# A change to a kernel

A Trainium2 kernel in raw Bass. Each change is traced through the code before it is run; then its result is given, and at the end why.

## The inputs

The reference program's inputs, by name, type and shape:

~~~text
x: float32 [64, 64, 256]
ctx_2048: float32 [64, 64, 256]
L0_xattn_q_w: float32 [256, 2048]
L0_xattn_q_b: float32 [2048]
L0_xattn_k_w: float32 [256, 2048]
L0_xattn_k_b: float32 [2048]
L0_xattn_v_w: float32 [256, 2048]
L0_xattn_v_b: float32 [2048]
L0_xattn_ki_w: float32 [256, 2048]
L0_xattn_ki_b: float32 [2048]
L0_xattn_vi_w: float32 [256, 2048]
L0_xattn_vi_b: float32 [2048]
L0_xattn_o_w: float32 [2048, 256]
L0_xattn_o_b: float32 [256]
L0_xattn_nq_s: float32 [2048]
L0_xattn_nkt_s: float32 [2048]
L0_xattn_nki_s: float32 [2048]
L0_ffn_ln_w: float32 [256]
L0_ffn_ln_b: float32 [256]
L0_ffn_W1: float32 [1024, 256]
L0_ffn_b1: float32 [1024]
L0_ffn_W2: float32 [256, 1024]
L0_ffn_b2: float32 [256]
~~~

## The kernel

This version passes the check below. Parts that the changes do not touch are left out, as marked.

~~~python
from contextlib import ExitStack
import concourse.bass as bass
from concourse import mybir
F32 = mybir.dt.float32
F16 = mybir.dt.float16
BF16 = mybir.dt.bfloat16
I32 = mybir.dt.int32
ALU = mybir.AluOpType
ACT = mybir.ActivationFunctionType
AX_X = mybir.AxisListType.X
P = 128
SEQ = 64
DIM = 256
KC = DIM // P
HEADS = 16
HEAD = 128
INNER = HEADS * HEAD
FF = 4 * DIM
FC = FF // P
TILE = 512
BLOCKS = TILE // P
QUAD = 4
GROUP = 32
# ... lines 24 to 29 left out
class Item:
    def __init__(self, value, first=None, last=None):
        self.value = value
        self.first = value if first is None else first
        self.last = self.first if last is None else last
    def __add__(self, k):
        return Item(self.value + k, self.first + k, self.last + k)
    def exists(self, total):
        inside = 0 <= self.first < total
        assert inside == (0 <= self.last < total), "a loop's turns have the same pieces of work"
        return inside
def passes(high_a, low_a, high_b, low_b):
    return ((high_a, high_b), (high_a, low_b), (low_a, high_b))
def build(nc, x, ctx_in, q_w, q_b, ki_w, ki_b, vi_w, vi_b, o_w, o_b, nq_s, nki_s,
# ... lines 44 to 48 left out
    n_blocks = tokens // P
# ... lines 50 to 54 left out
    with ExitStack() as keep:
        def sb(name, shape, dt, stack=keep):
            return stack.enter_context(nc.sbuf_tensor(name, shape, dt))
        def sem(name, stack=keep):
            return stack.enter_context(nc.semaphore(name))
# ... lines 60 to 67 left out
        gram_row = sb("gram_row", [P, 2 * DIM], F32)
        gram_const = sb("gram_const", [P, 2], F32)
        vecs = sb("vecs", [P, 5 * HEADS], F32)
        out_bias = sb("out_bias", [P, DIM], F32)
        b1_row = sb("b1_row", [P, FF], F32)
        b2_row = sb("b2_row", [P, DIM], F32)
        lnw_row = sb("lnw_row", [P, DIM], F32)
        lnb_row = sb("lnb_row", [P, DIM], F32)
        ident = sb("ident", [P, P], F32)
        ident_b = sb("ident_b", [P, P], BF16)
        ident_h = sb("ident_h", [P, P], F16)
        same_batch = sb("same_batch", [P, P], F32)
        spread = sb("spread", [P, 2, P], F32)
        diag_of = sb("diag_of", [P, SEQ], F32)
        minus_half = sb("minus_half", [P, 2], F32)
        bank = [keep.enter_context(nc.psum_tensor(f"bank{i}", [P, 512], F32)) for i in range(8)]
# ... lines 84 to 95 left out
def setup(nc, k):
    bank = k["bank"]
    ident, ident_b, vecs = k["ident"], k["ident_b"], k["vecs"]
    with ExitStack() as ctx:
        def sb(name, shape, dt):
            return ctx.enter_context(nc.sbuf_tensor(name, shape, dt))
        def sem(name):
            return ctx.enter_context(nc.semaphore(name))
        names = ["k", "q", "v", "o"]
        raw = {n: sb(f"raw_{n}", [P, KC * INNER], F32) for n in names}
# ... lines 106 to 108 left out
        w2_raw = sb("w2_raw", [P, KC * FF], F32)
        amax, expo, add, top = (sb(n, [P, FC * DIM // GROUP], F32) for n in ("amax", "expo", "add", "top"))
        nq_row = sb("nq_row", [P, INNER], F32)
        nk_row = sb("nk_row", [P, INNER], F32)
        vec_rows = sb("vec_rows", [5 * HEADS, HEAD], F32)
        wT = sb("wT", [P, HEADS, DIM + 1], F32)
        ob_row = sb("ob_row", [P, DIM], F32)
        corner = sb("corner", [P, P], F32)
        cols = sb("cols", [P, KC], F32)
        diag = sb("diag", [P, DIM], F32)
        squares = sb("squares", [P, 2 * HEADS], F32)
        square_sum = sb("square_sum", [P, 2], F32)
        ones = sb("ones", [P, P], F32)
        w_q = nk_row[:].bitcast(BF16)
        w1_q, w2_q = w_q[:, 0:FC * DIM], w_q[:, FC * DIM:2 * FC * DIM]
        loaded = {n: sem(f"loaded_{n}") for n in names}
        w1_loaded, w2_loaded = sem("w1_loaded"), sem("w2_loaded")
        vec_loaded, rows_loaded, norms_loaded = sem("vec_loaded"), sem("rows_loaded"), sem("norms_loaded")
        masks, ones_set = sem("masks"), sem("ones_set")
        vecs_mm, vecs_ready, bias_column = sem("vecs_mm"), sem("vecs_ready"), sem("bias_column")
        squared = sem("squared")
# ... lines 130 to 132 left out
        const_mm, obias_mm, obias_out = sem("const_mm"), sem("obias_mm"), sem("obias_out")
        column_out, diag_out, row_mm, row_out = sem("column_out"), sem("diag_out"), sem("row_mm"), sem("row_out")
        split_hi, split_lo = sem("split_hi"), sem("split_lo")
        scaled = sem("scaled")
        quant = sem("quant")
        ff_turned, ff_out = sem("ff_turned"), sem("ff_out")
        sources = {"k": "ki_w", "q": "q_w", "v": "vi_w", "o": "o_w"}
        n_turns = HEADS // 2
# ... lines 141 to 148 stand in the diff
                def load(n):
                    width = INNER if n != "o" else DIM
# ... lines 151 to 156 stand in the diff
                load("v")
# ... lines 158 to 173 stand in the diff
                    for t in range(1, n_turns, 2):
                        act.wait_ge(turned, order * n_turns + t + 1)
                        act.activation(wT[:, 2 * t:2 * t + 2, 0:DIM], bank[t % 2][:].rearrange("p (h n) -> p h n", h=2),
                                       ACT.Identity).then_inc(turned_odd, 1)
                def gram_high(order, g):
                    act.wait_ge(corner_mm, order + 1)
                    for c in range(KC):
                        act.activation(k["gram_h"][:, g, c, :], gram_banks[order][c][:, 0:DIM],
                                       ACT.Identity).then_inc(gram_hi, 1)
                turned_evacuation(0)
# ... lines 184 to 191 stand in the diff
                high_parts("k")
                gram_high(1, 0)
                for t in range(4):
                    act.wait_ge(ff_turned, t + 1)
                    src = bank[t % 2][:].bitcast(BF16)
                    dst = k["w1T"][:, t, :] if t < 2 else k["w2T"][:, 4 * (t - 2):4 * (t - 1), :].rearrange("p k n -> p (k n)")
                    act.activation(dst, src, ACT.Identity).then_inc(ff_out, 1)
            @block.gpsimd
            def _(pool):
                for t in (k["minus_half"], ident, k["same_batch"]):
                    pool.memset(t[:], -0.5 if t is k["minus_half"] else 0.0).then_inc(ones_set, 1)
                pool.memset(k["spread"][:], 0.0).then_inc(ones_set, 1)
                pool.memset(k["diag_of"][:], 0.0).then_inc(ones_set, 1)
                pool.memset(ones[:], 1.0).then_inc(ones_set, 1)
# ... lines 206 to 209 left out
                pool.tensor_copy(ident_b[:], ident[:]).then_inc(masks, 1)
                pool.tensor_copy(k["ident_h"][:], ident[:]).then_inc(masks, 1)
                for b in range(2):
                    rows = slice(b * SEQ, (b + 1) * SEQ)
                    pool.wait_ge(masks, 3 + 4 * b)
                    pool.memset(k["same_batch"][rows, rows], 1.0).then_inc(masks, 1)
                    pool.tensor_copy(k["diag_of"][rows, :], ident[rows, rows]).then_inc(masks, 1)
                    pool.tensor_copy(k["spread"][rows, b, 0:SEQ], ident[rows, rows]).then_inc(masks, 1)
                    pool.tensor_copy(k["spread"][rows, b, SEQ:P], ident[rows, rows]).then_inc(masks, 1)
                pool.wait_ge(masks, 11)
# ... lines 220 to 235 stand in the diff
                        dve.tensor_copy(wT[:, 2 * t:2 * t + 2, 0:DIM],
                                        bank[t % 2][:].rearrange("p (h n) -> p h n", h=2)).then_inc(turned_even, 1)
                def to_diagonal(i, sources, factor):
                    if i >= 1:
                        dve.wait_ge(row_mm, i)
                    for c, src in enumerate(sources):
                        dve.tensor_copy(cols[:, c:c + 1], src).then_inc(column_out, 1)
                    dve.wait_ge(column_out, KC * (i + 1))
# ... lines 244 to 254 stand in the diff
                                          ALU.subtract).then_inc(gram_lo, 1)
# ... lines 256 to 262 stand in the diff
                    dve.tensor_reduce(amax[:], grouped(w[:]), AX_X, ALU.max, apply_absolute_value=True).then_inc(quant, 1)
                    quantise_constants(dve, quant, base + 1, amax[:], expo[:], add[:], top[:])
                    dve.wait_ge(quant, base + 4)
                    dve.tensor_tensor(grouped(w[:]), grouped(w[:]), per_group(add[:]), ALU.add).then_inc(quant, 1)
                    dve.wait_ge(quant, base + 5)
                    dve.tensor_tensor(grouped(w[:]), grouped(w[:]), per_group(add[:]), ALU.subtract).then_inc(quant, 1)
# ... lines 269 to 296 stand in the diff
            def _(pe):
                def row_from_diagonal(i):
# ... lines 299 to 312 stand in the diff
                        if done >= 1:
                            pe.wait_ge(turned_even if t % 2 == 0 else turned_odd, done)
                        for h in range(2):
                            for c in range(KC):
                                mm = pe.transpose(bank[t % 2][:, (2 * h + c) * P:(2 * h + c + 1) * P],
# ... lines 318 to 323 stand in the diff
                    for c in range(KC):
                        for h in range(HEADS):
# ... lines 326 to 343 stand in the diff
                    pe.wait_ge(quant, QSTEPS * (t // 2 + 1))
                    dst = bank[t % 2][:].bitcast(BF16)
                    for i in range(8):
                        if t < 2:
                            src = w1_q[:, i * DIM + t * P:i * DIM + (t + 1) * P]
                        else:
                            kk, a = 4 * (t - 2) + i // 2, i % 2
                            src = w2_q[:, a * FF + kk * P:a * FF + (kk + 1) * P]
                        mm = pe.transpose(dst[:, i * P:(i + 1) * P], src, ident_b[:])
                    mm.then_inc(ff_turned, 1)
def main(nc, k):
    (wq_h, wq_l, wk_h, wk_l, wv_h, wv_l, wo_h, wo_l) = (k[n] for n in (
        "wq_h", "wq_l", "wk_h", "wk_l", "wv_h", "wv_l", "wo_h", "wo_l"))
    w1T, w2T, gram_h, gram_l, gram_row, gram_const = (k[n] for n in (
        "w1T", "w2T", "gram_h", "gram_l", "gram_row", "gram_const"))
    vecs, out_bias, b1_row, b2_row, lnw_row, lnb_row = (k[n] for n in (
        "vecs", "out_bias", "b1_row", "b2_row", "lnw_row", "lnb_row"))
    ident, ident_b, ident_h, same_batch, spread, diag_of, minus_half = (k[n] for n in (
        "ident", "ident_b", "ident_h", "same_batch", "spread", "diag_of", "minus_half"))
    x_rows, c_rows, out_rows = k["x_rows"], k["c_rows"], k["out_rows"]
    n_blocks, n_heads, n_pairs, n_tiles = k["n_blocks"], k["n_heads"], k["n_pairs"], k["n_tiles"]
    bank_s, bank_t, bank_prep, bank_ff = k["bank"][4:]
    with ExitStack() as ctx:
        def sb(name, shape, dt):
            return ctx.enter_context(nc.sbuf_tensor(name, shape, dt))
        def sem(name):
# ... lines 370 to 375 stand in the diff
        c_in = sb("c_in", [P, 2, DIM], F32)
        xn = sb("xn", [P, 2, DIM], F32)
        ln_stats, ln_mv, ln_rstd = sb("ln_stats", [P, 6], F32), sb("ln_mv", [P, 2], F32), sb("ln_rstd", [P, 1], F32)
        waiter = sb("waiter", [P, 1], F32)
        gy = sb("gy", [P, 2 * DIM], F32)
        ssq, ms, rms = sb("ssq", [P, 2], F32), sb("ms", [P, 2], F32), sb("rms", [P, 2], F32)
        rk_diag, f_block = sb("rk_diag", [P, SEQ], F32), sb("f_block", [P, SEQ], F32)
        factors = sb("factors", [P, 2 * TILE], F32)
        q_h, q_l = sb("q_h", [P, 2, 8, P], F16), sb("q_l", [P, 2, 8, P], F16)
# ... lines 385 to 391 left out
        p_T = sb("p_T", [P, 2, 2, 2, BLOCKS, 2, SEQ], F16)
# ... lines 393 to 411 left out
        zeroed = sem("zeroed")
        x_moved, c_moved = sem("x_moved"), sem("c_moved")
        x_in, c_arr, stored = [sem("x_in0"), sem("x_in1")], [sem("c_in0"), sem("c_in1")], [sem("st0"), sem("st1")]
# ... lines 415 to 419 left out
        xc_mm, gy_mm, fb_mm, fs_mm = (sem(n) for n in ("xc_mm", "gy_mm", "fb_mm", "fs_mm"))
        xc_hi, xc_lo = sem("xc_hi"), sem("xc_lo")
        ln_step, ln_pow, xn_done = sem("ln_step"), sem("ln_pow"), sem("xn_done")
        xres = sem("xres")
        gy_step, rms_pow, diag_done, fb_done, fs_done = (sem(n) for n in ("gy_step", "rms_pow", "diag_done", "fb_done", "fs_done"))
# ... lines 425 to 430 left out
        LN_STEPS, GY_STEPS, FA_STEPS, FA2_STEPS, FQ_STEPS, GQ_STEPS, OUT_STEPS = 3, 5, 3, 3, 4, 4, 2
        def at_tile(turn, per, k):
            return Item(turn.value * per + k, turn.first * per + k, turn.last * per + k)
        def block_of(turn, u, ahead):
            u += ahead
            return at_tile(turn, BLOCKS, u), turn + u // BLOCKS, u % BLOCKS
# ... lines 437 to 440 left out
        def need(eng, semaphore, item, total, per=1, step=None):
            if item.exists(total):
                eng.wait_ge(semaphore, item.value * per + (per if step is None else step))
        def half_count(b, u):
            return b.value * 8 + (16 - 8 * u)
        def prob_halves(parity_, i):
            rows = slice(i * SEQ, (i + 1) * SEQ)
            src = bank_t[rows, :].bitcast(F16).rearrange("p (m q) -> p m q", q=SEQ)
# ... lines 449 to 451 left out
        def move(eng, copy, dst, src, turn, chunk0, done):
            if turn.exists(n_tiles):
                need(eng, xc_lo, at_tile(turn, BLOCKS, BLOCKS - 1), n_blocks)
                copy(dst[:, :, chunk0:chunk0 + KC, :], src[:, :, chunk0:chunk0 + KC, :]).then_inc(done, 1)
        def turns(eng, body):
            for lo, hi in ((0, 1), (1, 2), (2, 3), (3, n_tiles - 2), (n_tiles - 2, n_tiles - 1), (n_tiles - 1, n_tiles)):
                if hi - lo == 1:
                    body(Item(lo))
                else:
                    with eng.Fori(lo, hi) as i:
                        body(Item(i, lo, hi - 1))
            for t in range(n_tiles, n_tiles + 2):
                body(Item(t))
        with nc.Block() as block:
            @block.sync
            def _(sp):
# ... lines 468 to 477 stand in the diff
                def body(turn):
                    for u in range(BLOCKS):
                        load(*block_of(turn, u, 6))
                        b, _, v = block_of(turn, u, -8)
                        if b.exists(n_blocks):
                            need(sp, y_done, b, n_blocks)
                            sp.dma_start(out_rows[bass.ds(b.value * P, P), :], y_out[:, v % 2, :]).then_inc(stored[v % 2], 16)
                turns(sp, body)
                for u in range(2):
                    sp.wait_ge(stored[u], 16 * (n_blocks // 2))
            @block.tensor
            def _(pe):
                def project(dst, w_h, w_l, j, chunk0):
                    for c in range(KC):
                        cols = slice(c * INNER + j * HEAD, c * INNER + (j + 1) * HEAD)
                        for i, (w, t) in enumerate(passes(w_h, w_l, xc_h, xc_l)):
                            mm = pe.matmul(dst[:], w[:, cols], tile_chunk(t, chunk0 + c),
# ... lines 495 to 533 left out
                def head_values(n, pair, quad_end, bank_a, u, s):
# ... lines 535 to 539 left out
                    for b in range(BLOCKS):
                        for i, (v, p) in enumerate(passes(v_h, v_l, 0, 1)):
                            mm = pe.matmul(bank_a[:, b * P:(b + 1) * P], v[:, u, b, s * HEAD:(s + 1) * HEAD],
                                           p_T[:, s // 2, p, s % 2, b, :, :], start=i == 0, stop=i == 2)
                    mm.then_inc(av_mm, 1)
                def out_block(n, quad_end, bank_o, quad, s):
# ... lines 546 to 550 left out
                    for h in range(QUAD):
                        head = QUAD * quad + h
                        for i, (a, w) in enumerate(passes(a_h, a_l, wo_h, wo_l)):
                            mm = pe.matmul(bank_o[:, 0:DIM], a[:, quad % 2, h, s * P:(s + 1) * P],
                                           w[:, head * DIM:(head + 1) * DIM],
                                           start=h == 0 and i == 0, stop=h == QUAD - 1 and i == 2)
                    mm.then_inc(o_mm, 1)
                def turn_probs(pair):
# ... lines 559 to 561 left out
                    need(pe, p_out, pair + -1, n_pairs, 2)
                    turned = bank_t[:].bitcast(F16).rearrange("p (i h b q) -> p i h b q", i=2, h=2, b=BLOCKS)
                    for i, part in enumerate((probs_h, probs_l)):
# ... lines 565 to 598 stand in the diff
                    if b.exists(n_blocks):
                        need(pe, fq_done, b, n_blocks)
                        need(pe, up_done, b + -1, n_blocks, 2)
                        need(pe, out_step, b + -2, n_blocks, OUT_STEPS, 1)
                        dst = bank_ff[:].bitcast(BF16)
                        for c in range(KC):
                            mm = pe.transpose(dst[:, c * P:(c + 1) * P], h_q[:, c * P:(c + 1) * P], ident_b[:])
                        mm.then_inc(ft1_mm, 1)
                def ff_up(b, half):
                    if b.exists(n_blocks):
# ... lines 609 to 611 left out
                        for c in range(KC):
                            mm = pe.matmul(bank_ff[:], h_T[:, c * P:(c + 1) * P], w1T[:, c, half * 512:(half + 1) * 512],
                                           start=c == 0, stop=c == KC - 1)
                        mm.then_inc(fl1_mm, 1)
                def ff_turn_mid(b):
                    if b.exists(n_blocks):
# ... lines 618 to 620 left out
                        dst = bank_ff[:].bitcast(BF16)
                        for c in range(FC):
                            mm = pe.transpose(dst[:, c * P:(c + 1) * P], g_q[:, c * P:(c + 1) * P], ident_b[:])
                        mm.then_inc(ft2_mm, 1)
                def ff_down(b):
                    if b.exists(n_blocks):
                        need(pe, gT_done, b, n_blocks)
                        for c in range(FC):
                            mm = pe.matmul(bank_ff[:, 0:DIM], g_T[:, c * P:(c + 1) * P], w2T[:, c, :],
                                           start=c == 0, stop=c == FC - 1)
                        mm.then_inc(fl2_mm, 1)
                def body(turn):
                    for j in range(HEADS):
# ... lines 634 to 647 left out
                        if s == 0:
                            turn_inputs(ahead, u)
                            ff_up(fresh + -1, 0)
                        if s == 1:
                            gram_block(ahead, u)
                            ff_up(fresh + -1, 1)
                        if s == 2:
                            ff_turn_mid(fresh + -2)
                        if s == 3:
                            key_factors(ahead)
# ... lines 658 to 671 stand in the diff
                def turned_out(j, i):
                    dst, src = prob_halves(((j - 3) // 2) % 2, i)
                    act.activation(dst, src, ACT.Identity).then_inc(p_out, 1)
                def body(turn):
                    for j in range(HEADS):
                        u, s = j // QUAD, j % QUAD
                        n = at_tile(turn, HEADS, j)
                        fresh = block_of(turn, u, -6)[0]
                        if n.exists(n_heads):
                            need(act, q_mm, n, n_heads)
                            half = slice((j % 2) * SEQ, (j % 2 + 1) * SEQ)
                            act.activation(q_h[:, j % 2, :, half], product_bank(j, "q")[:].rearrange("p (b t) -> p b t", t=SEQ),
                                           ACT.Identity, bias=vecs[:, j:j + 1]).then_inc(q_hi, 1)
# ... lines 685 to 703 left out
                        if s == 0 and b.exists(n_blocks):
                            need(act, ft1_mm, b, n_blocks)
                            act.activation(h_T[:], bank_ff[:].bitcast(BF16)[:, 0:DIM], ACT.Identity).then_inc(hT_done, 1)
# ... lines 707 to 716 left out
                        if s == 0:
                            inputs_high(turn, block_of(turn, u, 4)[0], u)
                        b = fresh + -2
                        if s == 2 and b.exists(n_blocks):
                            need(act, ft2_mm, b, n_blocks)
                            act.activation(g_T[:], bank_ff[:].bitcast(BF16), ACT.Identity).then_inc(gT_done, 1)
                        pair = at_tile(turn, 8, (j - 3) // 2)
# ... lines 724 to 740 stand in the diff
                def by_batch(ap):
                    return ap[:].rearrange("p (b t) -> p b t", t=SEQ)
                def over_keys(ap):
                    return ap[:].unsqueeze(2).to_broadcast([P, 8, SEQ])
                def inverse_root(dst, src, cols):
                    return pool.tensor_tensor(dst, src, minus_half[:, 0:cols], ALU.pow)
                def ln_power(b):
                    if b.exists(n_blocks):
                        need(pool, ln_step, b, n_blocks, LN_STEPS)
                        inverse_root(ln_rstd[:], ln_mv[:, 1:2], 1).then_inc(ln_pow, 1)
# ... lines 751 to 756 stand in the diff
                    need(pool, step, b, n_blocks)
                    return pool.tensor_tensor(dst, centred, rstd[:].to_broadcast([P, DIM]), ALU.mult)
                def block_norm(b, block_turn, u):
                    if b.exists(n_blocks):
                        need(pool, ln_pow, b, n_blocks)
                        need(pool, gy_step, b + -2, n_blocks, GY_STEPS, 3)
                        norm_rows(xn[:, u % 2, :], xn[:, u % 2, :], ring(block_turn, u), ln_mv, ln_rstd, b, xn_step).then_inc(xn_done, 1)
                        need(pool, xn_done, b, n_blocks)
                        x_b = ring(block_turn, u)
                        pool.tensor_tensor(x_b, x_b, out_bias[:], ALU.add).then_inc(xres, 1)
                def inner_norm(b, u):
# ... lines 768 to 770 left out
                    pool.tensor_tensor(ln_out[:], ln_out[:], lnw_row[:], ALU.mult).then_inc(h_step, 1)
                    need(pool, h_step, b, n_blocks, 2)
                    pool.tensor_tensor(h_in[:], ln_out[:], lnb_row[:], ALU.add).then_inc(h_done, 1)
                def round_groups(tmp, src, add, b, step):
                    pool.tensor_tensor(grouped(tmp[:]), grouped(src[:]), per_group(add[:]), ALU.add).then_inc(step, 1)
                    need(pool, step, b, n_blocks, 2, 1)
                    pool.tensor_tensor(grouped(tmp[:]), grouped(tmp[:]), per_group(add[:]), ALU.subtract).then_inc(step, 1)
                def body(turn):
                    for j in range(HEADS):
# ... lines 780 to 799 left out
                        if s == 0 and b.exists(n_blocks):
# ... lines 801 to 803 left out
                            _, block_turn, place = block_of(turn, u, -6)
# ... lines 805 to 820 left out
                        if s == 3:
                            block_norm(*block_of(turn, u, 5))
                            b, block_turn, _ = block_of(turn, u, -8)
                            if b.exists(n_blocks):
                                need(pool, out_step, b, n_blocks, OUT_STEPS)
                                before = b + -2
# ... lines 827 to 842 stand in the diff
                def low(dst, src, high, done):
                    dve.tensor_tensor(dst, src, high, ALU.subtract).then_inc(done, 1)
# ... lines 845 to 865 stand in the diff
                            dve.tensor_tensor_reduce(half, half, src[:, u % 2, :], 1.0, 0.0, ALU.mult, ALU.add,
                                                     ssq[:, i:i + 1]).then_inc(gy_step, 1)
                        need(dve, gy_step, b, n_blocks, GY_STEPS, 3)
                        need(dve, rms_pow, b + -1, n_blocks)
                        dve.scalar_tensor_tensor(ms[:], ssq[:], 1.0 / INNER, gram_const[:], ALU.mult,
                                                 ALU.add).then_inc(gy_step, 1)
                        need(dve, gy_step, b, n_blocks, GY_STEPS, 4)
                        dve.tensor_scalar(ms[:], ms[:], RMS_EPS, None, ALU.max).then_inc(gy_step, 1)
                def key_diagonal(b):
# ... lines 875 to 890 stand in the diff
                        need(dve, o_added, last, n_heads)
                        dve.bn_stats(f_stats[:], ring(block_turn, u)).then_inc(fa_step, 1)
                        need(dve, fa_step, b, n_blocks, FA_STEPS, 1)
# ... lines 894 to 896 left out
                        dve.tensor_scalar(f_mv[:, 1:2], f_mv[:, 1:2], LN_EPS, None, ALU.add).then_inc(fa_step, 1)
                def ff_inner_stats(b, block_turn, u):
                    if b.exists(n_blocks):
                        need(dve, xb_done, b, n_blocks)
                        dst = xb_block(u)
                        dve.bn_stats(g_stats[:], dst).then_inc(fa2_step, 1)
# ... lines 903 to 906 left out
                        dve.tensor_scalar(g_mv[:, 1:2], g_mv[:, 1:2], LN_EPS, None, ALU.add).then_inc(fa2_step, 1)
# ... lines 908 to 941 left out
                def body(turn):
                    for j in range(HEADS):
# ... lines 944 to 988 left out
                        if (n + -8).exists(n_heads):
# ... lines 990 to 993 left out
                            dve.tensor_tensor(x_b, product_bank(j, "o")[:, 0:DIM], x_b, ALU.add).then_inc(o_added, 1)
# ... lines 995 to 998 left out
                        if s == 1:
                            ff_inner_stats(*fresh)
                            square_sums(ahead, u)
                            ff_up_out(fresh[0] + -1, 1)
                            ff_quantised(fresh[0] + -2, gq_pool, g_tmp, g_top, g_q, gq_done)
                            ln_block(*block_of(turn, u, 5))
                        if s == 2:
                            key_diagonal(ahead)
                        if s == 3:
# ... lines 1008 to 1027 stand in the diff
        'L0_ffn_ln_b', 'L0_ffn_W1', 'L0_ffn_b1', 'L0_ffn_W2', 'L0_ffn_b2']
def kernel(**inputs):
    import numpy as _np
    import concourse.bacc as _bacc
# ... lines 1032 to 1044 left out
~~~

## The check

Each version is built for the chip and then run in the instruction-level simulator with its race detector on. The run must end, and the outputs must be finite and agree with the reference within bounds. A version can fail by a data race, a semaphore race, a deadlock, NaN or inf, wrong values, a read of memory that it has not written, or a refusal by the build. The simulator fills memory that was never written with NaN and refuses most reads of bytes that still belong to an earlier tile.

## Change 1, to the kernel above

~~~diff
--- before.py
+++ after.py
@@ -141,8 +141,6 @@
         QSTEPS = 7
         GRAMS = (("k", 1), ("q", 0))
         gram_banks = ((bank[2], bank[3]), (bank[4], bank[5]))
-        row_banks = (bank[6], bank[6], bank[7])
-        row_at = (0, DIM, DIM)
         with nc.Block() as block:
             @block.sync
             def _(sp):
@@ -151,6 +149,11 @@
                     sp.dma_start(raw[n][:].rearrange("p (c n) -> p c n", n=width),
                                  k[sources[n]].rearrange("(c p) n -> p c n", p=P)).then_inc(loaded[n], 16)
                 load("k")
+                for i, name in enumerate(("q_b", "ki_b", "nq_s", "nki_s", "vi_b")):
+                    sp.dma_start(vec_rows[i * HEADS:(i + 1) * HEADS, :],
+                                 k[name].rearrange("(h d) -> h d", d=HEAD)).then_inc(vec_loaded, 16)
+                for row, name in ((nq_row, "nq_s"), (nk_row, "nki_s")):
+                    sp.dma_start(row[:], k[name].unsqueeze(0).to_broadcast([P, INNER])).then_inc(norms_loaded, 16)
                 sp.dma_start(w1_raw[:].rearrange("p (a n) -> p a n", n=DIM),
                              k["W1"].rearrange("(a p) n -> p a n", p=P)).then_inc(w1_loaded, 16)
                 load("q")
@@ -158,16 +161,11 @@
                 sp.dma_start(w2_raw[:].rearrange("p (a n) -> p a n", n=FF),
                              k["W2"].rearrange("(a p) n -> p a n", p=P)).then_inc(w2_loaded, 16)
                 load("o")
+                for row, name in ((ob_row, "o_b"), (k["b1_row"], "b1"), (k["b2_row"], "b2"),
+                                  (k["lnw_row"], "ln_w"), (k["lnb_row"], "ln_b")):
+                    sp.dma_start(row[:], k[name].unsqueeze(0).to_broadcast([P, row.shape[1]])).then_inc(rows_loaded, 16)
             @block.scalar
             def _(act):
-                for i, name in enumerate(("q_b", "ki_b", "nq_s", "nki_s", "vi_b")):
-                    act.dma_start(vec_rows[i * HEADS:(i + 1) * HEADS, :],
-                                  k[name].rearrange("(h d) -> h d", d=HEAD)).then_inc(vec_loaded, 16)
-                for row, name in ((nq_row, "nq_s"), (nk_row, "nki_s")):
-                    act.dma_start(row[:], k[name].unsqueeze(0).to_broadcast([P, INNER])).then_inc(norms_loaded, 16)
-                for row, name in ((ob_row, "o_b"), (k["b1_row"], "b1"), (k["b2_row"], "b2"),
-                                  (k["lnw_row"], "ln_w"), (k["lnb_row"], "ln_b")):
-                    act.dma_start(row[:], k[name].unsqueeze(0).to_broadcast([P, row.shape[1]])).then_inc(rows_loaded, 16)
                 def high_parts(n):
                     act.activation(highs[n][:], raw[n][:], ACT.Identity).then_inc(split_hi, 1)
                 def turned_evacuation(order):
@@ -184,8 +182,8 @@
                 for n in ("q", "v"):
                     act.wait_ge(loaded[n], 16)
                     high_parts(n)
+                turned_evacuation(1)
                 gram_high(0, 1)
-                turned_evacuation(1)
                 act.wait_ge(loaded["o"], 16)
                 high_parts("o")
                 act.wait_ge(scaled, 3)
@@ -220,16 +218,8 @@
                 for i, n in enumerate(("q", "v", "o", "k")):
                     pool.wait_ge(split_hi, i + 1)
                     pool.tensor_tensor(lows[n][:], raw[n][:], highs[n][:], ALU.subtract).then_inc(split_lo, 1)
-                pool.wait_ge(split_lo, 4)
             @block.vector
             def _(dve):
-                dve.wait_ge(vecs_mm, 1)
-                dve.tensor_copy(vecs[:], bank[7][:, 0:5 * HEADS]).then_inc(vecs_ready, 1)
-                dve.wait_ge(vecs_ready, 1)
-                dve.tensor_tensor(squares[:], vecs[:, 0:2 * HEADS], vecs[:, 0:2 * HEADS], ALU.mult).then_inc(squared, 1)
-                dve.wait_ge(squared, 1)
-                dve.tensor_reduce(square_sum[:], squares[:].rearrange("p (g h) -> p g h", g=2), AX_X, ALU.add).then_inc(squared, 1)
-                dve.tensor_copy(wT[:, :, DIM], vecs[:, HEADS:2 * HEADS]).then_inc(bias_column, 1)
                 def turned_evacuation(order):
                     for t in range(0, n_turns, 2):
                         dve.wait_ge(turned, order * n_turns + t + 1)
@@ -244,11 +234,12 @@
                     for c in range(KC):
                         dve.tensor_scalar(diag[:, c * P:(c + 1) * P], ident[:], cols[:, c:c + 1], factor,
                                           ALU.mult, ALU.mult).then_inc(diag_out, 1)
-                def gram_parts(order, g):
+                def gram_corner(order):
                     dve.wait_ge(gram_mm, order + 1)
                     first, second = gram_banks[order]
                     dve.tensor_copy(corner[:], first[:, P:DIM]).then_inc(corner_out, 1)
                     to_diagonal(order, (first[:, DIM:DIM + 1], second[:, DIM:DIM + 1]), 2.0)
+                def gram_low(order, g):
                     dve.wait_ge(gram_hi, KC * (order + 1))
                     for c in range(KC):
                         dve.tensor_tensor(k["gram_l"][:, g, c, :], gram_banks[order][c][:, 0:DIM], k["gram_h"][:, g, c, :],
@@ -256,7 +247,7 @@
                     row_to_sbuf(order, k["gram_row"][:, g * DIM:(g + 1) * DIM])
                 def row_to_sbuf(i, dst):
                     dve.wait_ge(row_mm, i + 1)
-                    dve.tensor_copy(dst, row_banks[i][:, row_at[i]:row_at[i] + DIM]).then_inc(row_out, 1)
+                    dve.tensor_copy(dst, bank[6][:, i * DIM:(i + 1) * DIM]).then_inc(row_out, 1)
                 def quantise_weights(i, w, wq, arrived):
                     base = QSTEPS * i
                     dve.wait_ge(arrived, 16)
@@ -269,28 +260,35 @@
                     dve.wait_ge(quant, base + 6)
                     dve.tensor_tensor(grouped(wq), grouped(w[:]), per_group(top[:]), ALU.min).then_inc(quant, 1)
                 turned_evacuation(0)
+                dve.wait_ge(vecs_mm, 1)
+                dve.tensor_copy(vecs[:], bank[7][:, 0:5 * HEADS]).then_inc(vecs_ready, 1)
+                dve.wait_ge(vecs_ready, 1)
+                dve.tensor_tensor(squares[:], vecs[:, 0:2 * HEADS], vecs[:, 0:2 * HEADS], ALU.mult).then_inc(squared, 1)
+                dve.wait_ge(squared, 1)
+                dve.tensor_reduce(square_sum[:], squares[:].rearrange("p (g h) -> p g h", g=2), AX_X, ALU.add).then_inc(squared, 1)
+                dve.tensor_copy(wT[:, :, DIM], vecs[:, HEADS:2 * HEADS]).then_inc(bias_column, 1)
                 dve.wait_ge(norms_loaded, 32)
                 dve.tensor_tensor(nq_row[:], nq_row[:], nk_row[:], ALU.mult).then_inc(scaled, 1)
                 dve.wait_ge(scaled, 1)
                 quantise_weights(0, w1_raw, w1_q, w1_loaded)
-                gram_parts(0, 1)
+                gram_corner(0)
                 dve.tensor_copy(wT[:, :, DIM], vecs[:, 0:HEADS]).then_inc(bias_column, 1)
                 turned_evacuation(1)
                 dve.wait_ge(const_mm, 1)
                 dve.tensor_scalar(k["gram_const"][:], bank[7][:, 96:98], 1.0 / INNER, RMS_EPS, ALU.mult,
                                   ALU.add).then_inc(vecs_ready, 1)
+                gram_low(0, 1)
                 for c in range(KC):
                     part = raw["k"][:, c * INNER:(c + 1) * INNER]
                     dve.tensor_tensor(part, part, nq_row[:], ALU.mult).then_inc(scaled, 1)
-                gram_parts(1, 0)
                 hs = lambda i: vecs[:, i * HEADS:(i + 1) * HEADS]
                 dve.tensor_tensor(hs(2), hs(2), hs(3), ALU.mult).then_inc(vecs_ready, 1)
                 dve.wait_ge(vecs_ready, 3)
                 dve.tensor_tensor(hs(1), hs(1), hs(2), ALU.mult).then_inc(vecs_ready, 1)
+                quantise_weights(1, w2_raw, w2_q, w2_loaded)
+                gram_corner(1)
+                gram_low(1, 0)
                 dve.wait_ge(obias_mm, 1)
-                to_diagonal(2, (bank[7][:, 100:101], bank[7][:, 101:102]), 1.0)
-                quantise_weights(1, w2_raw, w2_q, w2_loaded)
-                dve.wait_ge(row_mm, 3)
                 dve.wait_ge(rows_loaded, 80)
                 dve.tensor_tensor(k["out_bias"][:], bank[7][:, DIM:2 * DIM], ob_row[:], ALU.add).then_inc(obias_out, 1)
             @block.tensor
@@ -299,14 +297,10 @@
                     pe.wait_ge(diag_out, KC * (i + 1))
                     if i == 1:
                         pe.wait_ge(row_out, 1)
-                    pe.matmul(row_banks[i][:, row_at[i]:row_at[i] + DIM], ones[:], diag[:], start=True,
+                    pe.matmul(bank[6][:, i * DIM:(i + 1) * DIM], ones[:], diag[:], start=True,
                               stop=True).then_inc(row_mm, 1)
                 pe.wait_ge(masks, 11)
-                pe.wait_ge(vec_loaded, 80)
-                pe.transpose(bank[7][:, 0:5 * HEADS], vec_rows[:], ident[0:5 * HEADS, 0:5 * HEADS]).then_inc(vecs_mm, 1)
-                pe.wait_ge(squared, 2)
-                pe.matmul(bank[7][:, 96:98], ones[:], square_sum[:], start=True, stop=True).then_inc(const_mm, 1)
-                for order, (n, g) in enumerate(GRAMS):
+                def turn_weight(order, n):
                     pe.wait_ge(loaded[n], 16)
                     for t in range(n_turns):
                         done = order * (n_turns // 2) + t // 2
@@ -318,6 +312,7 @@
                                                   raw[n][:, c * INNER + (2 * t + h) * HEAD:c * INNER + (2 * t + h + 1) * HEAD],
                                                   ident[:])
                         mm.then_inc(turned, 1)
+                def gram(order):
                     pe.wait_ge(turned_even, (order + 1) * n_turns // 2)
                     pe.wait_ge(turned_odd, (order + 1) * n_turns // 2)
                     pe.wait_ge(bias_column, order + 1)
@@ -326,18 +321,27 @@
                             mm = pe.matmul(gram_banks[order][c][:, c * P:DIM + 1], wT[:, h, c * P:(c + 1) * P],
                                            wT[:, h, c * P:DIM + 1], start=h == 0, stop=h == HEADS - 1)
                     mm.then_inc(gram_mm, 1)
+                def gram_corner(order):
                     pe.wait_ge(corner_out, order + 1)
                     pe.wait_ge(column_out, KC * (order + 1))
                     pe.transpose(gram_banks[order][1][:, 0:P], corner[:], ident[:]).then_inc(corner_mm, 1)
                     row_from_diagonal(order)
+                turn_weight(0, "k")
+                pe.wait_ge(vec_loaded, 80)
+                pe.transpose(bank[7][:, 0:5 * HEADS], vec_rows[:], ident[0:5 * HEADS, 0:5 * HEADS]).then_inc(vecs_mm, 1)
+                gram(0)
+                pe.wait_ge(squared, 2)
+                pe.matmul(bank[7][:, 96:98], ones[:], square_sum[:], start=True, stop=True).then_inc(const_mm, 1)
+                turn_weight(1, "q")
+                gram_corner(0)
+                gram(1)
                 pe.wait_ge(loaded["o"], 16)
                 pe.wait_ge(vecs_ready, 2)
-                for c in range(KC):
-                    for h in range(HEADS):
-                        mm = pe.matmul(bank[7][:, 100 + c:101 + c], raw["o"][:, h * DIM + c * P:h * DIM + (c + 1) * P],
-                                       vecs[:, 4 * HEADS + h:4 * HEADS + h + 1], start=h == 0, stop=h == HEADS - 1)
+                for h in range(HEADS):
+                    mm = pe.matmul(bank[7][:, DIM:2 * DIM], vecs[:, 4 * HEADS + h:4 * HEADS + h + 1].to_broadcast([P, P]),
+                                   raw["o"][:, h * DIM:(h + 1) * DIM], start=h == 0, stop=h == HEADS - 1)
                 mm.then_inc(obias_mm, 1)
-                row_from_diagonal(2)
+                gram_corner(1)
                 for t in range(4):
                     if t >= 2:
                         pe.wait_ge(ff_out, t - 1)
@@ -370,6 +374,8 @@
             return ctx.enter_context(nc.semaphore(name))
         def product_bank(j, product):
             return k["bank"][(j + "qvkao".index(product)) % 4]
+        def first_bank(u):
+            return (bank_s, bank_t, bank_ff, bank_prep)[u]
         xc_h, xc_l = sb("xc_h", [P, BLOCKS, 2 * KC, P], F16), sb("xc_l", [P, BLOCKS, 2 * KC, P], F16)
         next_h, next_l = sb("next_h", [P, BLOCKS, 2 * KC, P], F16), sb("next_l", [P, BLOCKS, 2 * KC, P], F16)
         x_ring = sb("x_ring", [P, RING * DIM], F32)
@@ -468,10 +474,10 @@
                 def load(b, turn, u):
                     if not b.exists(n_blocks):
                         return
-                    need(sp, gy_step, b + -2, n_blocks, GY_STEPS, 3)
                     need(sp, y_done, b + -RING, n_blocks)
                     rows = bass.ds(b.value * P, P)
                     sp.dma_start(ring(turn, u), x_rows[rows, :]).then_inc(x_in[u % 2], 16)
+                    need(sp, gy_step, b + -2, n_blocks, GY_STEPS, 3)
                     sp.dma_start(c_in[:, u % 2, :], c_rows[rows, :]).then_inc(c_arr[u % 2], 16)
                 for b in range(6):
                     load(*block_of(Item(0), 0, b))
@@ -565,34 +571,35 @@
                         for b in range(BLOCKS):
                             mm = pe.transpose(turned[:, i, :, b, :], part[:, b * P:(b + 1) * P], ident_h[:])
                     mm.then_inc(t_mm, 1)
-                def turn_inputs(b, u):
+                def turn_inputs(b, u, bank_p=bank_prep):
                     if not b.exists(n_blocks):
                         return
                     need(pe, xn_done, b, n_blocks)
                     pe.wait_ge(c_arr[u % 2], half_count(b, u % 2))
-                    need(pe, fs_done, b + -1, n_blocks)
+                    if b.first >= BLOCKS:
+                        need(pe, fs_done, b + -1, n_blocks)
                     for i, src in enumerate((xn, xn, c_in, c_in)):
-                        mm = pe.transpose(bank_prep[:, i * P:(i + 1) * P], src[:, u % 2, (i % 2) * P:(i % 2 + 1) * P], ident[:])
+                        mm = pe.transpose(bank_p[:, i * P:(i + 1) * P], src[:, u % 2, (i % 2) * P:(i % 2 + 1) * P], ident[:])
                     mm.then_inc(xc_mm, 1)
-                def gram_block(b, u):
+                def gram_block(b, u, bank_p=bank_prep):
                     if not b.exists(n_blocks):
                         return
                     need(pe, xc_lo, b, n_blocks)
                     for g in range(2):
                         for c in range(KC):
                             for i, (t, m) in enumerate(passes(next_h, next_l, gram_h, gram_l)):
-                                mm = pe.matmul(bank_prep[:, g * DIM:(g + 1) * DIM], t[:, u, 2 * g + c, :], m[:, g, c, :],
+                                mm = pe.matmul(bank_p[:, g * DIM:(g + 1) * DIM], t[:, u, 2 * g + c, :], m[:, g, c, :],
                                                start=c == 0 and i == 0, stop=c == KC - 1 and i == 2)
                     mm.then_inc(gy_mm, 1)
-                def key_factors(b):
+                def key_factors(b, bank_p=bank_prep):
                     if b.exists(n_blocks):
                         need(pe, diag_done, b, n_blocks)
-                        pe.matmul(bank_prep[:, 0:SEQ], same_batch[:], rk_diag[:], start=True, stop=True).then_inc(fb_mm, 1)
-                def spread_factors(b):
+                        pe.matmul(bank_p[:, 0:SEQ], same_batch[:], rk_diag[:], start=True, stop=True).then_inc(fb_mm, 1)
+                def spread_factors(b, bank_p=bank_prep):
                     if b.exists(n_blocks):
                         need(pe, fb_done, b, n_blocks)
                         for i in range(2):
-                            mm = pe.matmul(bank_prep[:, i * SEQ:(i + 1) * SEQ], spread[:, i, :], f_block[:],
+                            mm = pe.matmul(bank_p[:, i * SEQ:(i + 1) * SEQ], spread[:, i, :], f_block[:],
                                            start=True, stop=True)
                         mm.then_inc(fs_mm, 1)
                 def ff_turn_in(b):
@@ -658,14 +665,15 @@
                             ff_down(fresh + -2)
                         if j % 2 == 1:
                             turn_probs(at_tile(turn, 8, (j - 3) // 2))
-                pe.wait_ge(zeroed, 3)
-                for u in range(BLOCKS):
-                    b = Item(u)
-                    turn_inputs(b, u)
-                    gram_block(b, u)
-                    key_factors(b)
-                    if u < BLOCKS - 1:
-                        spread_factors(b)
+                for t in range(BLOCKS + 2):
+                    if t < BLOCKS:
+                        turn_inputs(Item(t), t, first_bank(t))
+                    if t >= 2:
+                        key_factors(Item(t - 2), first_bank(t - 2))
+                    if 1 <= t <= BLOCKS:
+                        gram_block(Item(t - 1), t - 1, first_bank(t - 1))
+                    if 2 <= t < BLOCKS + 1:
+                        spread_factors(Item(t - 2), first_bank(t - 2))
                 turns(pe, body)
             @block.scalar
             def _(act):
@@ -724,17 +732,17 @@
                         if j % 2 == 1 and pair.exists(n_pairs):
                             need(act, t_mm, pair, n_pairs)
                             turned_out(j, 0)
-                def inputs_high(turn, b, u):
+                def inputs_high(turn, b, u, bank_p=bank_prep):
                     if b.exists(n_blocks):
                         need(act, xc_mm, b, n_blocks)
                         need(act, c_moved, turn, n_tiles, 2)
-                        act.activation(next_h[:, u, :, :].rearrange("p s t -> p (s t)"), bank_prep[:],
+                        act.activation(next_h[:, u, :, :].rearrange("p s t -> p (s t)"), bank_p[:],
                                        ACT.Identity).then_inc(xc_hi, 1)
-                act.wait_ge(zeroed, 3)
                 for u in range(BLOCKS):
-                    inputs_high(Item(-1), Item(u), u)
+                    inputs_high(Item(-1), Item(u), u, first_bank(u))
                 move(act, act.copy, xc_h, next_h, Item(0), 0, x_moved)
                 move(act, act.copy, xc_h, next_h, Item(0), KC, c_moved)
+                act.wait_ge(zeroed, 3)
                 turns(act, body)
             @block.gpsimd
             def _(pool):
@@ -751,6 +759,7 @@
                 def rms_power(b):
                     if b.exists(n_blocks):
                         need(pool, gy_step, b, n_blocks, GY_STEPS)
+                        need(pool, fb_done, b + -1, n_blocks)
                         inverse_root(rms[:], ms[:], 2).then_inc(rms_pow, 1)
                 def norm_rows(dst, centred, src, mv, rstd, b, step):
                     pool.tensor_tensor(centred, src, mv[:, 0:1].to_broadcast([P, DIM]), ALU.subtract).then_inc(step, 1)
@@ -827,16 +836,18 @@
                                 if before.exists(n_blocks):
                                     pool.wait_ge(stored[u % 2], half_count(before, u % 2))
                                 pool.tensor_tensor(y_out[:, u % 2, :], res[:], ring(block_turn, u), ALU.add).then_inc(y_done, 1)
-                for t in (q_h, q_l, p_T):
-                    pool.memset(t[:].rearrange("p a b c -> p (a b c)") if len(t.shape) == 4
-                                else t[:].rearrange("p a b c d e f -> p (a b c d e f)"), 0.0).then_inc(zeroed, 1)
+                def zero(t):
+                    axes = " ".join("abcdef"[:len(t.shape) - 1])
+                    pool.memset(t[:].rearrange(f"p {axes} -> p ({axes})"), 0.0).then_inc(zeroed, 1)
                 start = Item(0)
                 ln_power(start)
                 block_norm(*block_of(start, 0, 0))
                 for u in range(BLOCKS):
-                    rms_power(Item(u))
                     ln_power(Item(u + 1))
                     block_norm(*block_of(start, u, 1))
+                    rms_power(Item(u))
+                    if u < BLOCKS - 1:
+                        zero((q_h, q_l, p_T)[u])
                 turns(pool, body)
             @block.vector
             def _(dve):
@@ -845,21 +856,22 @@
                 def ln_block(b, block_turn, u):
                     if b.exists(n_blocks):
                         dve.wait_ge(x_in[u % 2], half_count(b, u % 2))
+                        need(dve, xn_done, b + -1, n_blocks)
                         dve.bn_stats(ln_stats[:], ring(block_turn, u)).then_inc(ln_step, 1)
                         need(dve, ln_step, b, n_blocks, LN_STEPS, 1)
                         dve.memset(waiter[:], 0.0)
                         dve.bn_aggr(ln_mv[:], ln_stats[:]).then_inc(ln_step, 1)
                         need(dve, ln_step, b, n_blocks, LN_STEPS, 2)
                         dve.tensor_scalar(ln_mv[:, 1:2], ln_mv[:, 1:2], LN_EPS, None, ALU.add).then_inc(ln_step, 1)
-                def inputs_low(b, u):
+                def inputs_low(b, u, bank_p=bank_prep):
                     if b.exists(n_blocks):
                         need(dve, xc_hi, b, n_blocks)
-                        low(next_l[:, u, :, :].rearrange("p s t -> p (s t)"), bank_prep[:],
+                        low(next_l[:, u, :, :].rearrange("p s t -> p (s t)"), bank_p[:],
                             next_h[:, u, :, :].rearrange("p s t -> p (s t)"), xc_lo)
-                def square_sums(b, u):
+                def square_sums(b, u, bank_p=bank_prep):
                     if b.exists(n_blocks):
                         need(dve, gy_mm, b, n_blocks)
-                        dve.tensor_tensor(gy[:], bank_prep[:], gram_row[:], ALU.add).then_inc(gy_step, 1)
+                        dve.tensor_tensor(gy[:], bank_p[:], gram_row[:], ALU.add).then_inc(gy_step, 1)
                         need(dve, gy_step, b, n_blocks, GY_STEPS, 1)
                         for i, src in enumerate((xn, c_in)):
                             half = gy[:, i * DIM:(i + 1) * DIM]
@@ -875,16 +887,16 @@
                     if b.exists(n_blocks):
                         need(dve, rms_pow, b, n_blocks)
                         dve.tensor_scalar(rk_diag[:], diag_of[:], rms[:, 1:2], None, ALU.mult).then_inc(diag_done, 1)
-                def factor_block(b):
+                def factor_block(b, bank_p=bank_prep):
                     if b.exists(n_blocks):
                         need(dve, fb_mm, b, n_blocks)
-                        dve.tensor_scalar(f_block[:], bank_prep[:, 0:SEQ], rms[:, 0:1], float(HEAD) ** -0.5,
+                        dve.tensor_scalar(f_block[:], bank_p[:, 0:SEQ], rms[:, 0:1], float(HEAD) ** -0.5,
                                           ALU.mult, ALU.mult).then_inc(fb_done, 1)
-                def factor_store(b, block_turn, u):
+                def factor_store(b, block_turn, u, bank_p=bank_prep):
                     if b.exists(n_blocks):
                         need(dve, fs_mm, b, n_blocks)
                         at = (block_turn.value % 2) * TILE + u * P
-                        dve.tensor_copy(factors[:, bass.ds(at, P)], bank_prep[:, 0:P]).then_inc(fs_done, 1)
+                        dve.tensor_copy(factors[:, bass.ds(at, P)], bank_p[:, 0:P]).then_inc(fs_done, 1)
                 def ff_stats(b, block_turn, u):
                     if b.exists(n_blocks):
                         last = at_tile(block_turn, HEADS, HEADS - QUAD + u)
@@ -1008,20 +1020,24 @@
                             factor_block(ahead)
                             ff_mid_constants(fresh[0] + -1)
                             ff_out(*block_of(turn, u, -8))
-                dve.wait_ge(zeroed, 3)
                 start = Item(0)
                 ln_block(*block_of(start, 0, 0))
-                for u in range(BLOCKS):
-                    b = Item(u)
-                    inputs_low(b, u)
-                    ln_block(*block_of(start, u, 1))
-                    square_sums(b, u)
-                    key_diagonal(b)
-                    factor_block(b)
-                    if u < BLOCKS - 1:
-                        factor_store(*block_of(start, u, 0))
-                move(dve, dve.tensor_copy, xc_l, next_l, start, 0, x_moved)
-                move(dve, dve.tensor_copy, xc_l, next_l, start, KC, c_moved)
+                for t in range(BLOCKS + 2):
+                    if t < BLOCKS:
+                        inputs_low(Item(t), t, first_bank(t))
+                        ln_block(*block_of(start, t, 1))
+                    if t == BLOCKS - 1:
+                        move(dve, dve.tensor_copy, xc_l, next_l, start, 0, x_moved)
+                        move(dve, dve.tensor_copy, xc_l, next_l, start, KC, c_moved)
+                    if t >= 2:
+                        factor_block(Item(t - 2), first_bank(t - 2))
+                    if 1 <= t <= BLOCKS:
+                        square_sums(Item(t - 1), t - 1, first_bank(t - 1))
+                    if 2 <= t < BLOCKS + 1:
+                        factor_store(*block_of(start, t - 2, 0), first_bank(t - 2))
+                    if 1 <= t <= BLOCKS:
+                        key_diagonal(Item(t - 1))
+                dve.wait_ge(zeroed, 2)
                 turns(dve, body)
 _INS = ['x', 'ctx_2048', 'L0_xattn_q_w', 'L0_xattn_q_b', 'L0_xattn_ki_w', 'L0_xattn_ki_b', 'L0_xattn_vi_w',
         'L0_xattn_vi_b', 'L0_xattn_o_w', 'L0_xattn_o_b', 'L0_xattn_nq_s', 'L0_xattn_nki_s', 'L0_ffn_ln_w',
~~~

### Trace

1. The diff in order.
- Setup: `row_banks`/`row_at` go. Rows 0 and 1 still land in `bank[6]` at 0 and DIM.
- `sync`: takes over the vec, norm and row DMAs (`vec_loaded`, `norms_loaded`, `rows_loaded`).
- `scalar`: `turned_evacuation(1)` now precedes `gram_high(0, 1)`.
- `gpsimd`: the final `split_lo` wait goes.
- `vector`: the vecs work moves after `turned_evacuation(0)`; `gram_parts` is split into corner and low; the third diagonal goes.
- `tensor`: reordered; the output bias is now 16 matmuls with a broadcast stationary operand into `bank[7][:, DIM:2*DIM]`.
- Main: `first_bank(u)` gives bank_s, bank_t, bank_ff, bank_prep for blocks 0 to 3. The x load moves ahead of the `gy_step` wait. The prologues are skewed. The `zeroed` waits of ACT and DVE move; PE's goes. New needs: `fb_done` in `rms_power`, `xn_done` in `ln_block`.

2. DMA totals in setup. `vec_loaded` gets 5*16 = 80, `norms_loaded` 32, `rows_loaded` 80. The waits are 80, 32 and 80, each the full total, so no partial mix can satisfy them. Closed.

3. Can setup deadlock? PE runs turns of k, vecs transpose (`vecs_mm` 1), then `gram(0)`, which waits `bias_column` 1. DVE ends `turned_evacuation(0)`, waits `vecs_mm`, and writes vecs, squares and the bias column. PE proceeds, passes `squared` 2, and starts turning q. At t=0, done = 8//2 = 4, already reached. DVE gets `gram_mm` 1, finishes `gram_corner(0)` and evacuates even turns; ACT evacuates odd turns after the q and v highs. PE `gram_corner(0)` then gives `corner_mm` 1, ACT gives `gram_hi` 2, and DVE passes `gram_low(0, 1)`. In the second half DVE quantises W2, which needs only `w2_loaded`. `gram_corner(1)` needs `gram_mm` 2, and PE's copy of it comes after the bias. No cycle.

4. Does ACT overwrite `wT` while `gram(0)` reads it? Its first odd write waits `turned` >= 10, posted by transposes behind `gram(0)`. The Trainium skill (TensorE: Matmul & The Clock Gate) states matmuls start and complete in program order. Closed. `corner`, `cols` and `diag` are rewritten for order 1 after `gram_low(0, 1)` passed `row_mm` 1, the matmul behind the corner transpose.

5. `bank[7]`. The constant matmul follows `squared` 2, so the vecs copy has been read. The bias follows `vecs_ready` 2, posted by the read of columns 96:98. The new stationary operand is a `[P, P]` view of one vecs column (64 to 79) with step 0. The result row is sum over k of vecs[k]*raw_o[k, n] on every partition, 256 columns, one group: the right value. DVE changes vecs columns 16:48 meanwhile, which are disjoint. Bank 6 row 1 waits `row_out` 1.

6. Removed `split_lo` wait. No value consumer inside setup used it. The final `obias_out` write of DVE also has no closing wait, although main reads `out_bias`; the block's own closing code is not printed, so no finding rests here.

7. Skewed prologue, middle trip t=2. PE: `turn_inputs(2)` in bank_ff, `key_factors(0)` in bank_s, `gram_block(1)` in bank_t, `spread_factors(0)`. DVE: `inputs_low(2)`, `ln_block(3)`, `factor_block(0)`, `square_sums(1)`, `factor_store(0)`, `key_diagonal(1)`. `key_factors(0)` needs `diag_done` 1, posted at t=1. `rk_diag` is rewritten at t=2 only after `fb_mm` 1. `f_block` is rewritten by `factor_block(1)` after `factor_store(0)` saw `fs_mm` 1. Pool's `rms_power(1)` waits `fb_done` 1 before replacing `rms`. Pool's `block_norm(3)` needs `gy_step` of block 1, given at t=2; `ln_block(3)` needs `xn_done` 3, which is block 2 and depends on block 0's sums from t=1. No cycle. At t=5 block 3 gets its factor block in bank_prep, and its spread is left to the body in that same bank. The `fs_done` need starts at block 4 and waits for 4.

8. Early banks used by the body. Could PE write scores into bank_s while DVE still stores factors? The score lines are left out. The low part of q is produced after DVE's prologue, but that ordering cannot be quoted. No finding.

9. Zeroing. `zero((q_h, q_l, p_T)[u])` gives order q_h, q_l, p_T. ACT waits 3 before writing q_h or `turned_out`. DVE waits 2, covering q_h and q_l. The patterns have 3 and 6 axis names for shapes of 4 and 7 dims, which fits.

10. The x load. New order:
`sp.dma_start(ring(turn, u), x_rows[rows, :]).then_inc(x_in[u % 2], 16)`
`need(sp, gy_step, b + -2, n_blocks, GY_STEPS, 3)`
Trips by hand: b=0 issues x0 on `x_in[0]`, no wait (block -2 does not exist), then c0. b=1 issues x1 on `x_in[1]`, then c1. b=2: `need(sp, y_done, b + -RING, ...)` names a block before 0 for a ring that holds the six preloaded blocks, so no wait; x2 is issued on `x_in[0]`. Only afterwards does the queue wait for `gy_step` of block 0. Is x0 known to have landed when x2 starts? Nothing printed on SP waits for it.

11. What does the reader wait for? `dve.wait_ge(x_in[u % 2], half_count(b, u % 2))`: for b=0 this is 0*8 + 16 = 16. x0 and x2 each raise `x_in[0]` by 16, one per SDMA engine. The Trainium skill (DMA: Bandwidth & Descriptors) says completion is not FIFO per issuing engine, and that with two DMAs in flight on one semaphore the count can fill before the first has fully landed. So 16 can be reached by, say, 12 increments of x0 and 4 of x2. In the old order the wait on `gy_step` of b-2 stood before the x load, and those sums come after that block's x was waited for; that was the guard.

12. Does it close later? At b=4, x4 is issued after c3, whose wait was `gy_step` of block 1; x2 is block 2, so it is still unproven. At b=6 the last wait covers block 3, not 4. The gap repeats each trip. The c loads keep the guard: c2 waits `gy_step` of block 0, step 3. `ring` bytes themselves are distinct for these blocks, so the clash concerns the semaphore before any reuse of memory.

13. Weighing. Setup, the skewed prologue and the zeroing show no failure in the printed lines. The unclosed item is `x_in[0]`, at the very first loads: a wait for 16 that increments of x0 or x2 can meet. A stale read of the ring by `bn_stats` would be its consequence, but the wait's ambiguity is met first. The forecast is a semaphore race, with the reserve that the detector might take DMAs of one queue as ordered.

Verdict before the run: it fails with a semaphore race (chance of passing: 24 in 100).

### Result

The version failed with a semaphore race.

~~~text
SemaphoreRace: DVE (I-15433) waits for semaphore $139 x_in0 >= 16, which can be met by SP (I-477) (incremented it to 16) and also by SP (I-481) (incremented it to 32): on hardware the wait may pass after either.
~~~

## Trying a fix

Steps 10 and 11 found it: I-477 is x0, I-481 is x2, both on `x_in0`, and DVE waits for 16. The x load needs its own proof that block b-2's count was consumed; `ln_step`, posted after that wait, supplies it without holding x for `gy_step`.

~~~diff
--- before.py
+++ after.py
@@ -476,4 +476,5 @@
                         return
                     need(sp, y_done, b + -RING, n_blocks)
+                    need(sp, ln_step, b + -2, n_blocks, LN_STEPS, 1)
                     rows = bass.ds(b.value * P, P)
                     sp.dma_start(ring(turn, u), x_rows[rows, :]).then_inc(x_in[u % 2], 16)
~~~

Each x load now follows DVE's `x_in` wait for block b-2, so its increments follow that wait. `ln_block(0)` runs before x2 is needed, so no cycle arises. Restoring the `gy_step` wait before x2 would deadlock: DVE runs `ln_block(2)` before `square_sums(0)`. The c loads keep their guard. The remaining risk is a second fault in left-out lines, perhaps early banks or the relaxed `zeroed` waits, which the first race hid. Chance of passing: 77 in 100.

The patched version passed the check.

The pass confirms that the `ln_step` wait cures the race: each x load now follows DVE's wait on block b-2. It gives up a little lead, since x waits for that block's first `ln_step`. The forecast's deadlock from restoring the `gy_step` wait follows from the printed order, but no run tested it. The early banks and `zeroed` waits raised nothing here. The patched version was not run on a chip.

## Why change 1 failed

For a wait for at least a count, an increment that it did not count is safe when ordered after that wait, or after the increments that it counted. The increments of x2 were ordered after neither, and the message reports exactly that. Before the change, `gy_step` ordered both loads of a pair. The Trainium skill (DMA: Bandwidth & Descriptors) reports stale reads on trn2 when two DMAs in flight share a semaphore, so a chip can be harmed, though no chip run is shown.

The trace in hindsight. The verdict before the run was right, and steps 10 and 11 decided it. The message settles step 13's reserve that the detector "might take DMAs of one queue as ordered". Step 12 is false about x4 and x6. In the new prologue DVE runs `ln_block(2)` at t=1, before `square_sums(1)` at t=2, and `ln_block(4)` at t=3, before `square_sums(3)` at t=4. The `gy_step` waits ahead of c3 and c5 therefore already prove that x2 and x4 were waited for. The gap is open at x2, and in the printed order it next opens at x7, because the body runs `square_sums(ahead, u)` before `ln_block(*block_of(turn, u, 5))`. Step 10 leaned on the left-out value of `RING`. Steps 6 and 8 left doubts over the block's closing code and the score lines; the patched version keeps those lines, so its pass closes them for the simulator only.

To carry over. When a DMA is moved ahead of a wait on its issuing queue, check whether that wait also proved that the previous DMA on the same semaphore had been waited for by its reader, or had fully landed, even if the destination bytes differ. If it did, look for another wait that proves one of the two.
